# A change to a kernel

A Trainium2 kernel in raw Bass. Each change is traced through the code before it is run; then its result is given, and at the end why.

## The inputs

The reference program's inputs, by name, type and shape:

~~~text
L0_attn_x: float32 [4, 1024, 256]
L0_attn_qkv_w: float32 [768, 256]
L0_attn_qkv_b: float32 [768]
L0_attn_proj_w: float32 [256, 256]
L0_attn_proj_b: float32 [256]
L0_ffn_centroids: float32 [8, 256]
L0_ffn_ln_g: float32 [8, 256]
L0_ffn_ln_b: float32 [8, 256]
L0_ffn_w1: float32 [8, 1024, 256]
L0_ffn_b1: float32 [8, 1024]
L0_ffn_w2: float32 [8, 256, 1024]
L0_ffn_b2: float32 [8, 256]
~~~

## The kernel

This version passes the check below. Parts that the changes do not touch are left out, as marked.

~~~python
import concourse.bass as bass
from concourse import mybir
from contextlib import ExitStack
F32 = mybir.dt.float32
BF16 = mybir.dt.bfloat16
I32 = mybir.dt.int32
U32 = mybir.dt.uint32
ALU = mybir.AluOpType
ACT = mybir.ActivationFunctionType
AX = mybir.AxisListType
P = 128
BATCH, SEQ, DIM = 4, 1024, 256
HEADS, HD = 16, 16
# ... lines 14 to 18 left out
QH = 4
QB = HEADS // QH
NQ = BATCH * QB
KB = SEQ // P
# ... lines 23 to 32 left out
MROWS = 3
# ... lines 34 to 43 left out
COL_S, COL_B, COL_K, COL_GATE, COL_ID = range(DIM, DIM + 5)
# ... lines 45 to 51 left out
C_ID, C_ML, C_MR, C_LT, C_IOTA, C_RIOTA, C_IOTAP, C_BLK, C_SLOT, C_ID32, C_TRI, C_ROW, C_REST, C_END = (
    0, 128, 384, 512, 640, 648, 656, 657, 689, 728, 760, 824, 863, 865)
class Step:
    def __init__(self, const, reg=None, unroll=1):
        self.const, self.reg, self.unroll = const, reg, unroll
    def __add__(self, k):
        return Step(self.const + k, self.reg, self.unroll)
    def value(self):
        return self.const if self.reg is None else self.reg * self.unroll + self.const
    def within(self, total):
        return self.reg is not None or 0 <= self.const < total
    def ring(self, n):
        assert self.reg is None or self.unroll % n == 0
        return self.const % n
def run_steps(eng, emit, first, lo, hi, last, unroll):
    for n in range(first, lo):
        emit(Step(n))
    assert (hi - lo) % unroll == 0
    with eng.Fori(0, (hi - lo) // unroll) as reg:
        for u in range(unroll):
            emit(Step(lo + u, reg, unroll))
    for n in range(hi, last):
        emit(Step(n))
def wait(eng, sem, step, per=1, plus=0, alone=None):
    if step.reg is None:
        if per * step.const + plus > 0:
            eng.wait_ge(sem, per * step.const + plus)
    else:
        assert per * step.const + plus > 0
        eng.wait_ge(sem, step.reg * (per * step.unroll) + (per * step.const + plus))
        if alone is not None:
            eng.sem_inc(alone, 1)
def wait_dma(eng, sems, step, count=1, alone=None):
    n = len(sems)
    slot = step.ring(n)
    if step.reg is None:
        eng.wait_ge(sems[slot], 16 * count * (step.const // n + 1))
    else:
        eng.wait_ge(sems[slot], step.reg * (16 * count * step.unroll // n) + 16 * count * (step.const // n + 1))
        if alone is not None:
            eng.sem_inc(alone, 1)
def program(nc, x, x_feat, w_qkv, b_qk, b_val, w_proj, w_proj_out, b_proj, cent, w_exp, cols, b2, consts, rope, out):
    ctx = ExitStack()
    with ctx:
        def sem(name):
            return ctx.enter_context(nc.semaphore(name))
# ... lines 98 to 112 left out
        inv_d = dram("inverse_sums", [NQ, QH, SEQ], F32)
# ... lines 114 to 123 left out
        cst = ctx.enter_context(nc.sbuf_tensor("cst", [P, C_END], F32))
        ident = cst[:, C_ID:C_ID + P]
# ... lines 126 to 178 left out
        def spread_inverse(sp, Q):
# ... lines 180 to 183 left out
            sp.dma_start(inv_all[half:half + HALF, :],
                         inv_d[Q].unsqueeze(1).to_broadcast([QH, HD, SEQ])).then_inc(s_rb, 16)
        def normalize_out(eng, pair):
            eng.wait_ge(s_rb, 32 * (pair + 1))
            eng.wait_ge(s_oc, 32 * QH * (pair + 1))
            b, c = divmod(pair, DC)
            eng.tensor_tensor(o_feat[b][:, c, :], o_feat[b][:, c, :], inv_all, ALU.mult).then_inc(s_nm, 1)
# ... lines 191 to 205 left out
        def add_value_bias(dve, src):
            dve.wait_ge(s_bw, 1)
            dve.tensor_tensor(bp[:, 0:DIM], src[0:1, :], bp[:, 0:DIM], ALU.add).then_inc(s_bw, 1)
# ... lines 209 to 212 left out
        def split_bias(pool):
            pool.wait_ge(s_bw, 4)
            for j in range(NSPLIT - 1):
# ... lines 216 to 218 left out
                pool.tensor_tensor(bpp[:, NSPLIT - 1, :] if last else bp[:, :], bp[:, :], bpp[:, j, :],
                                   ALU.subtract).then_inc(s_bs, 1)
# ... lines 221 to 231 left out
        def centre_centroids(dve, src):
            dve.wait_ge(s_cs, 1)
            dve.tensor_tensor(ctc[:, :, 0:NE], ct[:, :, :], src[:, 0:NE].unsqueeze(1).to_broadcast([P, DC, NE]), ALU.subtract).then_inc(s_cc, 1)
        def keep_bias_columns(dve, src):
            dve.wait_ge(s_cs, 2)
            dve.tensor_copy(bcol[:, :], src[:, NE:NE + DC]).then_inc(s_cc, 1)
# ... lines 238 to 242 left out
        def keep_bias_logits(dve, src):
            dve.wait_ge(s_bw, 3)
            dve.tensor_copy(bp[:, DIM:DIM + NE], src[0:1, 0:NE]).then_inc(s_bw, 1)
# ... lines 246 to 250 left out
        def keep_weight_logits(act, src):
            return act.activation(wp[:, :, DIM:DIM + NE], src.rearrange("p (c n) -> p c n", c=DC), ACT.Copy)
        with nc.sbuf_tensor("q_stack", [P, RS, 2, GH * SEQ], BF16) as qs, \
                nc.sbuf_tensor("k_stack", [P, RS, 2, GH * SEQ], BF16) as ks:
            s_stk = [sem(f"stack_loaded{i}") for i in range(RS)]
            s_fix = sem("fixed_rows_preset")
            phase_project_attend(nc, x, x_feat, w_qkv, b_qk, consts, rope, parts_d, w_exp, s_w, arena, v_all, spare, cst, ident, eps,
# ... lines 258 to 267 left out
        phase_route_experts(nc, x, pay_d, load_w1, load_rows, rows, s_rl, w2s, w1b, s_w1, cols, b2, cst, ident, eps, slot_tab, col, b2r,
                            wp, bp3, ones3, xl, o_feat, arena[:, spare:NE * WCOLS], s_b3, out, gate,
                            o_late[:, 0, :], w_exp, s_late, s_nm, place_out, invert_sums, store_inverse, spread_inverse, normalize_out)
def load_stack(sp, Q, qs, ks, parts_d, s_stk, steps=range(STACK_LOADS)):
# ... lines 272 to 275 left out
    for half in range(2):
        main, extra = half * HALF, (1 - half) * HALF
        for p in range(2):
            if step in steps:
                sp.dma_start(qs[main + 2 * HD * p:main + 2 * HD * (p + 1), r, half, :],
                             rows_of(0, p, half).rearrange("a d c n -> (a d c) n").unsqueeze(1)
                             .to_broadcast([HD, 2, GH * SEQ])).then_inc(s_stk[r], 16)
# ... lines 283 to 297 left out
def phase_project_attend(nc, x, x_feat, w_qkv, b_qk, consts, rope, parts_d, w_exp, s_w, arena, v_all, spare, cst, ident, eps,
# ... lines 299 to 302 left out
    with ExitStack() as ctx:
        def sb(name, shape, dt=F32):
            return ctx.enter_context(nc.sbuf_tensor(name, shape, dt))
        def ps(name, shape, dt=F32):
            return ctx.enter_context(nc.psum_tensor(name, shape, dt))
        def sem(name):
            return ctx.enter_context(nc.semaphore(name))
# ... lines 310 to 378 left out
        def tiles_act(n):
            return sum(by_act(t) for t in range(n))
# ... lines 381 to 391 left out
        scale = float(HD) ** -0.5
# ... lines 393 to 396 left out
              for at in (spare, spare + QH * QW, spare2, spare2 + QH * QW)]
        ml = sb("B_mask_left", [P, 2, P], BF16)
        mr = sb("B_mask_right", [P, 2, HALF], BF16)
        bmx = sb("B_block_max", [P, QH, KB * KB])
        mo = sb("B_max_of_blocks", [P, QH * KB])
        mx = sb("B_mx", [P, 2, MROWS, GH * KB])
        MAXR = QH * KB * MROWS
        n0 = sb("B_n0", [MAXR, P], BF16)
        n1 = sb("B_n1", [MAXR, P], BF16)
# ... lines 406 to 411 stand in the diff
        s_ones = sem("B_masks_preset")
        s_bm = sem("B_maxima_preset")
        s_warm = sem("B_exp_ready")
        s_vone = sem("B_v_preset")
        s_full = sem("B_item_written")
# ... lines 417 to 422 stand in the diff
        s_s = sem("B_scores")
        s_e = sem("B_exp")
        s_k = sem("B_masked")
        s_pv = sem("B_pv")
        subs = [(c, kb, max(0, kb - 4 * c) * P) for c in range(2) for kb in range(4 * c + 4)]
        diag = [i for i, (c, kb, _) in enumerate(subs) if kb >= 4 * c]
        ends = [max(i for i, s in enumerate(subs) if s[0] == c) for c in range(2)]
        assert len(subs) == SUB
        banks = [[(t, 0, 4, 0)] for t in range(4, KB)]
# ... lines 432 to 445 left out
        MAXT = "maxima transposed"
        MAX_AT = 5
        ITEM_AT = (2, 6, 7, 10, 10, 15, 15, 20, 24, 24, 26, 28, 30, 32, 38, 41, 44, 44)
        PV_AT = ((3, 2), (7, 2), (12, 3), (15, 2), (20, 3), (24, 3), (24, 2), (24, 1), (38, 3), (41, 3), (44, 3), (44, 2))
        SHARE = [2 if off >= 2 * P else 1 for _, _, off in subs]
        exps = [QH // n for n in SHARE]
        exps_to = [sum(exps[:k]) for k in range(SUB + 1)]
        EXPS = exps_to[SUB]
        def score_bank(Q, s, j):
# ... lines 455 to 460 stand in the diff
        for gap in range(SUB * QH):
            plan += [(gap, MAXT)] * (gap == MAX_AT)
            plan += [(gap, item) for item in range(UNITS) if ITEM_AT[item] == gap]
        FIRST_AT = (0, 0, 0, 0, 0, 24, 24, 28, 30, 32, 38, 39, 40, 41, 42, 44, 45, 47)
        first_plan = [(0, 0), (0, MAXT)] + [(FIRST_AT[item], item) for item in range(1, UNITS)]
        ITEMS = len(plan)
        def plan_of(i):
            return first_plan if i.const == 0 else plan
        assert ITEMS == UNITS + 1
        def present(i, item):
            Q = i if item == MAXT else i + 1
            return Q if Q.within(NQ) else None
        def before(i):
            if i.reg is not None:
                i = Step(1)
            return sum(present(Step(m), e[1]) is not None for m in range(-1, i.const) for e in plan) - ITEMS * i.const
        def number(i, item):
            at = [e[1] for e in plan_of(i)].index(item)
            return before(i) + sum(present(i, e[1]) is not None for e in plan_of(i)[:at])
# ... lines 480 to 483 left out
        def x_logits(g):
            return ps_i[0][:, 1, 0:P] if g < 6 else ps_bc[:, (g - 6) * P:(g - 5) * P]
        def weight_columns():
            return ps_bc[:, 2 * P:2 * P + DC * NE]
        def ahead(i, item):
            return i.const == -1 and item < DRAIN
        def buffer(i, item):
            return ps_i[0] if ahead(i, item) else ps_i[(ITEMS * i.const + number(i, item)) % 2]
        def out_ring(Q):
# ... lines 493 to 500 stand in the diff
        def sub_at(i, k):
            return (i + -1, k + SUB - LATE) if k < LATE else (i, k - LATE)
        def steps(eng, emit):
            for n in range(NQ + 1):
                emit(Step(n))
        with nc.Block() as block:
            @block.sync
            def _(sp):
                def load_x(g):
# ... lines 510 to 530 left out
                sp.dma_start(cst[:, 0:C_ML], consts[:, 0:C_ML]).then_inc(s_cst, 16)
# ... lines 532 to 538 left out
                sp.dma_start(cst[:, C_ML:C_END], consts[:, C_ML:C_END]).then_inc(s_cr, 16)
                load_first(sp)
                sp.wait_ge(s_cr, 16)
                for h in range(NH + 1):
# ... lines 543 to 551 left out
                    if 5 <= h < 8:
                        load_stack(sp, Step(0), qs, ks, parts_d, s_stk, range(5 * (h - 5), 5 * (h - 4)))
                    if 10 <= h < 14:
                        load_stack(sp, Step(1), qs, ks, parts_d, s_stk, range(4 * (h - 10), 4 * (h - 9)))
# ... lines 556 to 565 left out
                def emit(n):
# ... lines 567 to 570 left out
                    if n.within(NQ):
                        wait(sp, s_n3, n, 1, 1)
                        for half in range(2):
                            sp.dma_start(qs[SROWS[half]:SROWS[half] + MROWS, n.ring(R), half, :],
                                         nm[half * MAXR // 2:(half + 1) * MAXR // 2, :]).then_inc(s_row, 16)
# ... lines 576 to 584 left out
                    if Q.within(NQ):
                        load(Q)
                steps(sp, emit)
                store_inverse(sp, NQ - 2)
                spread_inverse(sp, NQ - 2)
            @block.gpsimd
            def _(pool):
# ... lines 592 to 599 left out
                def part3(m):
                    pool.wait_ge(s_p2, m + 1)
                    pool.tensor_tensor(parts(m, 2), res[:, m % 2, :, :], parts(m, 1), ALU.subtract).then_inc(s_p3, 1)
                for h in range(NH):
                    for c, op in ((0, ALU.subtract), (1, ALU.add)):
# ... lines 605 to 608 left out
                for m in range(LATE_REST, NH):
                    pool.wait_ge(s_p1, m + 1)
                    pool.wait_ge(s_p3, m - 1)
                    pool.tensor_tensor(res[:, m % 2, :, :], rot[:, m % 2, :, :], parts(m, 0), ALU.subtract).then_inc(s_r1, 1)
# ... lines 613 to 615 left out
                def copy_values(Q):
                    if Q.within(NQ):
# ... lines 618 to 624 left out
                copy_values(Step(0))
                def emit(i):
# ... lines 627 to 632 left out
                    if i.const == 3:
                        pool.memset(padrow, 0.0).then_inc(s_pad0, 1)
                        pool.wait_ge(s_pad0, 1)
                        pool.tensor_copy(padrow[:, COL_ID:COL_ID + 1].bitcast(I32), cst[:, C_IOTAP:C_IOTAP + 1].bitcast(I32)).then_inc(s_pad0, 1)
                    if i.const == 14:
                        pool.wait_ge(s_pad, 16 * (NE + 1))
                    copy_values(i + 1)
                    for k in range(SUB):
                        if k == NM_AT + 1:
# ... lines 642 to 654 stand in the diff
                            normalize_out(pool, i.const // 2 - 2)
                        if Q.within(NQ) and s in diag:
                            for p in range(2):
                                wait(pool, s_e, Q, EXPS, exps_to[s] + (2 * p + 2) // SHARE[s])
                                block_p = pr[s % PR][:, p:QH:GH, 0:P]
                                pool.affine_select(out=block_p, in_=block_p, compare_op=ALU.is_ge, fill=0.0, base=0,
                                                   pattern=[[0, 2], [1, P]], channel_multiplier=-1).then_inc(s_k, 1)
                steps(pool, emit)
                pool.wait_ge(s_w, 16 * LOADED)
            @block.scalar
            def _(act):
# ... lines 666 to 671 left out
                def stats(t):
                    g, i = t // TG, t % TG
                    if g < NG and by_act(t):
# ... lines 675 to 677 left out
                        act.activation(junk[:, 0, :], xt[:, g % XR, i, :], ACT.Copy, scale=-1.0 / (HD * DIM),
                                       accum_out=mv[:, g % 2, i, 0:1]).then_inc(s_mean, 1)
                        act.wait_ge(s_mean, tiles_act(t + 1))
                        act.activation(junk[:, 1, :], xt[:, g % XR, i, :], ACT.Square, bias=mv[:, g % 2, i, 0:1],
                                       scale=1.0 / HD, accum_out=mv[:, g % 2, i, 1:2]).then_inc(s_sq, 1)
                def value(t):
# ... lines 684 to 686 left out
                    act.activation(v_all[:, t, :], ps_v[:, t % 2, :], ACT.Copy, scale=sd[:, g % 4, 1, t % TG:t % TG + 1]).then_inc(s_v, 1)
# ... lines 688 to 692 left out
                act.activation(ml[:, :, :], cst[:, C_ML:C_MR].rearrange("p (a n) -> p a n", a=2), ACT.Copy).then_inc(s_ones, 1)
                act.activation(mr[:, :, :], cst[:, C_MR:C_LT].rearrange("p (a n) -> p a n", a=2), ACT.Copy).then_inc(s_ones, 1)
                for h in range(NH + 1):
# ... lines 696 to 699 left out
                    if m >= 0:
# ... lines 701 to 703 left out
                        act.activation(parts(m, 0), rot[:, m % 2, :, :], ACT.Copy).then_inc(s_p1, 1)
# ... lines 705 to 707 left out
                    if h in X_AT:
                        g = X_AT[h]
                        act.wait_ge(s_xl, g + 1)
                        act.activation(oacc[:, g // TG, g % TG * P:(g % TG + 1) * P], x_logits(g), ACT.Copy).then_inc(s_xe, 1)
                    if h == NH - 1:
                        act.wait_ge(s_wx, 1)
                        keep_weight_logits(act, weight_columns()).then_inc(s_xe, 1)
                    if m >= 0:
                        act.wait_ge(s_r1, m + 1)
                        act.activation(parts(m, 1), res[:, m % 2, :, :], ACT.Copy).then_inc(s_p2, 1)
                    if h % 2 == 1:
                        root(h // 2 + 2)
                act.wait_ge(s_xl, NG + 1)
                act.activation(xl[:, :, :], ps_qk[0][:, :, :].rearrange("p c (t n) -> p (c t) n", n=32)[:, :, 0:NE], ACT.Copy).then_inc(s_xe, 1)
                act.activation(junk[:, 0, 0:1], eps, ACT.Exp).then_inc(s_warm, 1)
# ... lines 723 to 734 stand in the diff
                            wait(act, s_s, Q, QH * SUB, QH * s + n * (u + 1))
                            act.activation(pr[s % PR][:, h:h + 2 * n - 1:2, 0:W],
                                           ps_s[(EXPS * Q.const + exps_to[s] + u) % R][:, 0:n * W].rearrange("p (h n) -> p h n", h=n),
                                           ACT.Exp, scale=scale).then_inc(s_e, 1)
                        if s in (EVAC, ends[0] + 1 + EVAC):
                            QE, ce = (Q, 0) if s > EVAC else (Q + -1, 1)
                            if QE.within(NQ):
# ... lines 742 to 747 stand in the diff
                        for s in s_st:
                            act.wait_ge(s, 64)
                    if Q.const >= 2 and c == 0:
                        act.wait_ge(s_oc, 16 * QH * (Q.const - 1))
                        act.wait_ge(s_dc, 16 * QH * (Q.const - 1))
                    act.activation(out_ring(Q.const)[:, c * QW:(c + 1) * QW], ps_o[:, :], ACT.Copy).then_inc(s_oe, 1)
                steps(act, emit)
            @block.vector
            def _(dve):
# ... lines 757 to 777 left out
                def centre(k):
                    src = ps_v[:, 0, :] if k == 2 else ps_qk[k][:, 0, 0:DIM]
                    dve.wait_ge(s_wm, k + 1)
                    dve.tensor_tensor(wq[:, :, k * DIM:(k + 1) * DIM], wq[:, :, k * DIM:(k + 1) * DIM],
                                      src.unsqueeze(1).to_broadcast([P, DC, DIM]), ALU.subtract).then_inc(s_wc, 1)
                def normalize(g):
                    if g < NG:
                        dve.wait_ge(s_xf[g % XR], 16 * (g // XR + 1))
                        dve.wait_ge(s_bc, g + 1)
                        if g >= 2:
                            dve.wait_ge(s_qk, 4 * (g - 1))
                        dve.tensor_tensor(z[:, g % 2, :, :], xf[:, g % XR, :, :],
                                          ps_bc[:, :].unsqueeze(1).to_broadcast([P, DC, QW]), ALU.mult).then_inc(s_z, 1)
# ... lines 791 to 804 stand in the diff
                                          src[:, :, :].rearrange("p c (b n) -> p c b n", n=P),
                                          AX.X, ALU.max).then_inc(s_free, 1)
                        if item == UNITS - 1:
                            wait_free(dve, i, item)
                            dve.tensor_reduce(mo[:, :], bmx[:, :, :].rearrange("p h (t b) -> p (h t) b", t=KB),
                                              AX.X, ALU.max).then_inc(s_mc, 1)
                            wait(dve, s_mc, Q, 2, 1)
                            dve.tensor_copy(mx[:, :, :, :], mo[:, :].rearrange("p (a n) -> p a n", a=2).unsqueeze(2)
                                            .to_broadcast([P, 2, MROWS, GH * KB])).then_inc(s_mc, 1)
# ... lines 814 to 828 left out
                for h in range(NH):
                    m = h - 1
                    if h < NH:
# ... lines 832 to 835 left out
                        for k, (out, at, c, table) in enumerate(products(h)):
# ... lines 837 to 841 left out
                            dve.scalar_tensor_tensor(out=out[:, h % 2, at, :], in0=ps_qk[h % 2][:, c, :], scalar=bq[:, n:n + 1],
                                                     in1=rp[:, table, positions(h)], op0=ALU.add, op1=ALU.mult).then_inc(s_pr, 1)
# ... lines 844 to 851 left out
                    for item in AHEAD.get(h, ())[:-1]:
                        reduce_item(Step(-1), item)
                    if 0 <= m < LATE_REST:
# ... lines 855 to 857 left out
                        dve.tensor_tensor(res[:, m % 2, :, :], rot[:, m % 2, :, :], parts(m, 0), ALU.subtract).then_inc(s_r1, 1)
# ... lines 859 to 865 left out
                    for item in AHEAD.get(h, ())[-1:]:
                        reduce_item(Step(-1), item)
                for item in range(DRAIN, UNITS):
                    reduce_item(Step(-1), item)
                dve.wait_ge(s_cr, 16)
                def emit(i):
                    for _, item in plan_of(i):
                        if present(i, item) is not None:
# ... lines 874 to 876 left out
                    if i.const == NQ:
# ... lines 878 to 880 left out
            def _(pe):
                def spread(g):
                    if g < NG:
                        pe.wait_ge(s_rs, g + 1)
                        pe.wait_ge(s_z, g)
                        for t in range(TG):
                            mm = pe.transpose(ps_bc[:, t * P:(t + 1) * P], sd[:, g % 4, 1, t:t + 1].to_broadcast([P, P]), ident)
# ... lines 888 to 900 left out
                pe.wait_ge(s_wl, 16)
                def means(k):
                    dst = ps_v[:, 0, :] if k == 2 else ps_qk[k][:, 0, 0:DIM]
                    for c in range(DC):
                        mm = pe.matmul(dst, mean[:, :], wq[:, c, k * DIM:(k + 1) * DIM], start=(c == 0), stop=(c == DC - 1))
                    mm.then_inc(s_wm, 1)
                def put_item(i, item):
                    Q = present(i, item)
                    dst = buffer(i, item)
# ... lines 910 to 924 stand in the diff
                                for half in range(2):
                                    at = half * HALF
                                    pe.matmul(dst[:, half, :].rearrange("p (b m n) -> p b m n", m=2, n=HALF)[:, :, m, :],
                                              ml[at:at + HALF, m, :],
                                              mr[at:at + HALF, m, :].unsqueeze(1).to_broadcast([HALF, 4, HALF]),
                                              start=(m == 0), stop=False, tile_position=(at, 0))
                            first = 4 * (b - len(banks))
                            parts = [(first + u, first + u, 1, u) for u in range(4)]
                        else:
# ... lines 934 to 942 left out
                def put_items(i, gap):
                    for item in [e[1] for e in plan_of(i) if e[0] == gap]:
                        if present(i, item) is not None:
# ... lines 946 to 963 left out
                for h in range(NH):
# ... lines 965 to 982 left out
                    for item in AHEAD.get(h, ())[:-1]:
                        put_item(Step(-1), item)
# ... lines 985 to 993 left out
                    for item in AHEAD.get(h, ())[-1:]:
                        put_item(Step(-1), item)
# ... lines 996 to 1005 left out
                for item in range(DRAIN, UNITS):
                    put_item(Step(-1), item)
# ... lines 1008 to 1044 left out
                def emit(i):
                    for k in range(SUB):
                        Q, s = sub_at(i, k)
                        for j in range(QH):
                            put_items(i, QH * k + j)
                            for lag in [lag for gap, lag in PV_AT if gap == QH * k + j]:
                                QV, sv = (Q, s - lag) if s >= lag else (Q + -1, s + SUB - lag)
                                if QV.within(NQ):
                                    pv(QV, sv)
                            if Q.within(NQ):
                                scores(Q, s, j)
                steps(pe, emit)
def phase_route_experts(nc, x, pay_d, load_w1, load_rows, rows, s_rl, w2s, w1b, s_w1, cols, b2, cst, ident, eps, slot_tab, col, b2r,
                        wp, bp3, ones3, xl, o_feat, room, s_b3, out, gate,
                        o_last, w_exp, s_late, s_nm, place_out, invert_sums, store_inverse, spread_inverse, normalize_out):
    with ExitStack() as ctx:
        def sb(name, shape, dt=F32):
            return ctx.enter_context(nc.sbuf_tensor("C_" + name, shape, dt))
        def ps(name, shape, dt=F32):
            return ctx.enter_context(nc.psum_tensor("C_" + name, shape, dt))
        def sem(name):
            return ctx.enter_context(nc.semaphore("C_" + name))
# ... lines 1067 to 1069 left out
        starts = [sum(GROUPS[:g]) for g in range(NG + 1)]
        FIRST = GROUPS[:FIRST_GROUPS]
        FT = sum(FIRST)
# ... lines 1073 to 1153 left out
        def steps(eng, emit):
            run_steps(eng, emit, -1, RD, NSLOT - 3, NSLOT + 1, RD)
        def expert(eng, S):
            return eng.value_load(slot_tab[0:1, 0, bass.ds(S.value(), 1)], min_val=0, max_val=NE - 1)
        def expert_of(eng, S, known):
            if S.reg is not None:
                return expert(eng, S)
            if S.const not in known:
                known[S.const] = expert(eng, S)
            return known[S.const]
        def whole_table(eng, n):
            if n.const == FIRST_SLOTS - 1:
                eng.wait_ge(s_tab, 4)
        with nc.Block() as block:
            @block.sync
            def _(sp):
                for h in range(2 * NT // G):
# ... lines 1171 to 1173 left out
                    if h == 0:
                        place_out(sp, NQ - 1, o_last)
                    if h == 4:
                        store_inverse(sp, NQ - 1)
                    if h == 5:
                        spread_inverse(sp, NQ - 1)
                sp.dma_start(col[:, :, :], cols).then_inc(s_fl, 16)
                sp.dma_start(b2r[:, :], b2.partition_broadcast(P)).then_inc(s_fl, 16)
                for e in range(LOADED, NE):
                    if e == OUT_AT_WEIGHTS:
                        sp.wait_ge(s_pj, KB)
                    if e == INV_AT_WEIGHTS:
                        sp.wait_ge(s_nm, NQ // 2)
                    sp.dma_start(w2s[:, e * W2C:(e + 1) * W2C], w_exp[e][:, W1C:WCOLS]).then_inc(s_late, 16)
                sp.wait_ge(s_tab, 2)
                load_w1(sp, Step(0))
                for g in range(FIRST_GROUPS):
                    sp.wait_ge(s_sc[g], 16 * GROUPS[g])
                for S in range(2):
                    load_rows(sp, Step(S))
                load_w1(sp, Step(1))
                def rows_of(S):
                    if S.within(NSLOT):
                        if S.reg is not None or S.const >= RD:
                            wait(sp, s_res, S, 1, 1 - RD, alone=gate)
                        load_rows(sp, S)
                def emit(n):
# ... lines 1201 to 1205 left out
                    if n.reg is not None or n.const >= 0:
                        rows_of(S)
                    if S.within(NSLOT) and (S.reg is not None or S.const >= 2):
                        wait(sp, s_m1[1], n, 1, 1, alone=gate)
# ... lines 1210 to 1212 left out
            def _(pool):
                pool.tensor_copy(xr[:, :, COL_ID].bitcast(I32), cst[:, C_ID32:C_ID32 + NT].bitcast(I32)).then_inc(s_id, 1)
# ... lines 1215 to 1222 left out
                def emit(n):
                    S = n + -1
                    if S.within(NSLOT):
                        wait(pool, s_res, S, 1, 1, alone=gate)
                        wait(pool, s_ids, S, 1, 1, alone=gate)
                        if S.reg is not None or S.const >= 1:
                            wait_dma(pool, s_out, S + -1, alone=gate)
# ... lines 1230 to 1235 left out
            def _(act):
                known = {}
                def roots(g):
# ... lines 1239 to 1242 left out
                    act.activation(sd[:, 1, of(g)], mv[:, of(g), 1], ACT.Sqrt, bias=eps2[:, :], scale=1.0 + EPS).then_inc(s_sd, 1)
                def normalize(S):
                    if S.within(NSLOT):
# ... lines 1246 to 1249 left out
                        act.activation(zz[:, S.ring(2), :], row[:, 0:DIM], ACT.Identity, bias=row[:, COL_B:COL_B + 1],
                                       scale=row[:, COL_S:COL_S + 1]).then_inc(s_zz, 1)
                for w in range(NP):
                    if w == NP - 1 - RD:
                        act.wait_ge(s_tab, 2)
                    if NP - 1 - RD <= w < NP - 1:
                        expert_of(act, Step(w - (NP - 1 - RD)), known)
# ... lines 1257 to 1261 left out
                normalize(Step(0))
                def turned_rows(S):
                    if S.within(NSLOT):
# ... lines 1265 to 1267 left out
                        for c in range(DC):
                            act.activation(xT[:, S.ring(2), c, :], ps_x[:, c, :], ACT.Identity,
                                           bias=col[:, bass.ds(e1, 1), DC + c], scale=col[:, bass.ds(e1, 1), c]).then_inc(s_xt, 1)
                def emit(n):
                    whole_table(act, n)
                    S = n
                    if S.within(NSLOT):
# ... lines 1275 to 1280 left out
                    if n.reg is None and n.const == 0:
                        roots(NG - 2)
                        roots(NG - 1)
                    if n.reg is None and n.const == -1:
                        normalize(n + 2)
                    if n.reg is not None or n.const != 0:
                        turned_rows(n + 1)
                    if n.reg is None and n.const == -1:
# ... lines 1289 to 1292 left out
                    if S.within(NSLOT):
                        wait_dma(act, s_rl, S)
                        wait(act, s_res, S, 1, -1)
                        act.activation(al[:, S.ring(2), 0:1], rows[:, S.ring(RD), COL_GATE:COL_GATE + 1], ACT.Exp,
                                       scale=-1.0).then_inc(s_ex, 1)
                steps(act, emit)
            @block.vector
            def _(dve):
                known = {}
                dve.tensor_copy(lt[:, 0, :], cst[:, C_LT:C_LT + P]).then_inc(s_pre, 1)
                dve.memset(lt[:, 1, :], 1.0).then_inc(s_pre, 1)
                dve.tensor_scalar(seen[:, :], cst[:, C_IOTA:C_IOTA + NE], float(REGION), float(P), ALU.mult, ALU.add).then_inc(s_pre, 1)
# ... lines 1305 to 1309 left out
                def add(u):
# ... lines 1311 to 1314 left out
                    dve.tensor_tensor(two, ps_p[:, at:at + 2, 0:DIM], two, ALU.add).then_inc(s_x2, 1)
                    dve.tensor_tensor(xl[:, n - 1:n + 1, :], ps_p[:, at:at + 2, DIM:DIM + NE], xl[:, n - 1:n + 1, :],
                                      ALU.add).then_inc(s_lg, 1)
# ... lines 1318 to 1326 left out
                def one_hot(g):
                    r, k = g % 2, GROUPS[g]
                    riota = cst[:, C_RIOTA:C_RIOTA + NE].unsqueeze(1).to_broadcast([P, k, NE])
                    def over_experts(ap):
                        return ap.unsqueeze(2).to_broadcast([P, k, NE])
# ... lines 1332 to 1336 left out
                    dve.tensor_tensor(pick[:, 0:k, :], ge[:, 0:k, :], riota, ALU.mult).then_inc(s_tp, 1)
# ... lines 1338 to 1343 left out
                def positions(g):
# ... lines 1345 to 1347 left out
                    dve.tensor_tensor(rank[:, 0:k, :], ps_k[:, 0:k, :], seen[:, :].unsqueeze(1).to_broadcast([P, k, NE]),
                                      ALU.add).then_inc(s_rc, 1)
                    dve.wait_ge(s_rc, 3 * g + 1)
                    dve.tensor_tensor(seen[:, :], ps_k[:, G, :], seen[:, :], ALU.add).then_inc(s_sn, 1)
                    dve.tensor_tensor(mine[:, 0:k, :], rank[:, 0:k, :], hot[:, r, 0:k, :], ALU.mult).then_inc(s_rc, 1)
                    dve.wait_ge(s_rc, 3 * g + 2)
                    dve.tensor_reduce(posf[:, 0:k], mine[:, 0:k, :], AX.X, ALU.add).then_inc(s_rc, 1)
                    dve.wait_ge(s_rc, 3 * g + 3)
                    dve.tensor_copy(posi[:, of(g)], posf[:, 0:k]).then_inc(s_ps, 1)
                def row_scalars(g):
# ... lines 1358 to 1361 left out
                    dve.tensor_tensor(xr[:, of(g), COL_K], sd[:, 1, of(g)], sd[:, 2, of(g)], ALU.mult).then_inc(s_sb, 1)
                    dve.tensor_tensor(xr[:, of(g), COL_GATE], top[:, of(g)], sd[:, 2, of(g)], ALU.mult).then_inc(s_sb, 1)
                    dve.wait_ge(s_sb, 4 * g + 1)
                    dve.scalar_tensor_tensor(out=xr[:, of(g), COL_B], in0=mv[:, of(g), 0], scalar=-1.0, in1=xr[:, of(g), COL_S],
                                             op0=ALU.mult, op1=ALU.mult).then_inc(s_sb, 1)
                def totals(j, groups):
                    dve.wait_ge(s_sn, groups)
                    return dve.scalar_tensor_tensor(out=cnt[:, j, :], in0=cst[0:1, C_IOTA:C_IOTA + NE], scalar=-float(REGION),
                                                    in1=seen[0:1, :], op0=ALU.mult, op1=ALU.add)
                def blocks(j, first, count, op):
                    return dve.tensor_tensor(more[:, :, 0:count], cnt[:, j, :].unsqueeze(2).to_broadcast([1, NE, count]),
                                             cst[0:1, C_BLK + first:C_BLK + first + count].unsqueeze(1).to_broadcast([1, NE, count]), op)
                def up_to(src):
                    return dve.tensor_tensor(tri[:, :, :], src.unsqueeze(1).to_broadcast([1, NE, NE]),
                                             cst[0:1, C_TRI:C_TRI + NE * NE].rearrange("p (a b) -> p a b", a=NE), ALU.mult)
                def past(src, count):
                    return dve.tensor_tensor(tab[:, 0:count, :], cst[0:1, C_SLOT:C_SLOT + count].unsqueeze(2).to_broadcast([1, count, NE]),
                                             src.unsqueeze(1).to_broadcast([1, count, NE]), ALU.is_ge)
                def over_slots(j, i, count):
                    return dve.tensor_tensor(tab2[:, j, 0:count, :], tab[:, 0:count, :], step[:, i, :].unsqueeze(1).to_broadcast([1, count, NE]),
                                             ALU.mult)
                def first_table():
# ... lines 1384 to 1388 left out
                    dve.tensor_reduce(ns[:, 0, :], more[:, :, 0:FT], AX.X, ALU.add).then_inc(s_t1, 1)
                    dve.wait_ge(s_t1, 3)
                    up_to(ns[:, 0, :]).then_inc(s_t1, 1)
                    dve.tensor_scalar(step[:, 0, :], ns[:, 0, :], -float(P), float(REGION), ALU.mult, ALU.add).then_inc(s_t1, 1)
                    dve.wait_ge(s_t1, 4)
                    dve.tensor_reduce(ns[:, 1, :], tri[:, :, :], AX.X, ALU.add).then_inc(s_t1, 1)
# ... lines 1395 to 1397 left out
                    dve.tensor_reduce(es[:, 0, 0:F], tab[:, 0:F, :], AX.X, ALU.add).then_inc(s_t1, 1)
# ... lines 1399 to 1402 left out
                    dve.tensor_reduce(es[:, 1, 0:F], tab2[:, 0, 0:F, :], AX.X, ALU.add).then_inc(s_t1, 1)
                    dve.wait_ge(s_t1, 10)
                    dve.tensor_tensor(slot_tab[:, 1, 0:F], es[:, 1, 0:F], cst[0:1, C_ROW:C_ROW + F], ALU.add).then_inc(s_tab, 1)
                def used_slots():
# ... lines 1407 to 1410 left out
                    dve.tensor_tensor(used[:, 1:NE], step[:, 1, 1:NE], step[:, 1, 0:NE - 1], ALU.subtract).then_inc(s_t1, 1)
                    dve.wait_ge(s_t1, 13)
                    dve.tensor_scalar(tail0[:, :], used[:, 0:1], float(P), None, ALU.mult).then_inc(s_t1, 1)
                def rest_counts():
                    dve.wait_ge(s_t1, 14)
                    totals(1, NG).then_inc(s_t2, 1)
                    dve.tensor_scalar(ends[:, 0:NE], seen[0:1, :], -float(P), None, ALU.add).then_inc(s_t2, 1)
                    dve.wait_ge(s_t2, 2)
                    blocks(1, 0, NT, ALU.is_gt).then_inc(s_t2, 1)
                    dve.tensor_tensor(step[:, 1, :], ends[:, 1:NE + 1], ends[:, 0:NE], ALU.subtract).then_inc(s_t2, 1)
                    dve.wait_ge(s_t2, 3)
                    dve.tensor_reduce(ns[:, 2, :], more[:, :, :], AX.X, ALU.add).then_inc(s_t2, 1)
                    dve.wait_ge(s_t2, 5)
                    dve.tensor_tensor(ns[:, 3, :], ns[:, 2, :], used[:, 0:NE], ALU.subtract).then_inc(s_t2, 1)
                    dve.tensor_tensor(step[:, 2, :], ns[:, 2, :], used[:, 1:NE + 1], ALU.subtract).then_inc(s_t2, 1)
# ... lines 1426 to 1428 left out
                    dve.tensor_scalar(step[:, 0, :], step[:, 2, :], -float(P), float(REGION), ALU.mult, ALU.add).then_inc(s_t2, 1)
                    dve.wait_ge(s_t2, 8)
                    dve.tensor_reduce(ns[:, 1, :], tri[:, :, :], AX.X, ALU.add).then_inc(s_t2, 1)
                def rest_table():
# ... lines 1433 to 1436 left out
                    dve.tensor_reduce(es[:, 0, :], tab[:, :, :], AX.X, ALU.add).then_inc(s_t2, 1)
# ... lines 1438 to 1442 left out
                    dve.tensor_reduce(es[:, 1:3, :], tab2[:, :, :, :], AX.X, ALU.add).then_inc(s_t2, 1)
                    dve.wait_ge(s_t2, 15)
                    dve.scalar_tensor_tensor(out=es[:, 3, :], in0=es[:, 1, :], scalar=tail0[:, 0:1], in1=cst[0:1, C_ROW:C_ROW + REST],
                                             op0=ALU.add, op1=ALU.add).then_inc(s_t2, 1)
                    dve.wait_ge(s_t2, 16)
                    dve.scalar_tensor_tensor(out=slot_tab[:, 1, F:NSLOT], in0=es[:, 2, :], scalar=ends[:, 0:1], in1=es[:, 3, :],
                                             op0=ALU.add, op1=ALU.min).then_inc(s_tab, 1)
                for u in range(NP):
                    add(u)
                    if u == 2:
                        invert_sums(dve, NQ - 1)
                    if u == 7:
                        normalize_out(dve, NQ // 2 - 1)
# ... lines 1456 to 1468 left out
                    if u in (2 * FIRST_GROUPS + 2, 2 * FIRST_GROUPS + 4):
                        dve.wait_ge(s_tab, 2)
                        expert_of(dve, Step(u // 2 - FIRST_GROUPS - 1), known)
# ... lines 1472 to 1476 left out
                def tail(S):
                    if S.within(NSLOT):
                        row = rows[:, S.ring(RD), :]
                        wait(dve, s_zz, S, 1, 1)
                        dve.scalar_tensor_tensor(out=row[:, 0:DIM], in0=zz[:, S.ring(2), :], scalar=row[:, COL_K:COL_K + 1], in1=row[:, 0:DIM],
                                                 op0=ALU.mult, op1=ALU.add).then_inc(s_tl, 1)
                dve.wait_ge(s_tab, 2)
                dve.wait_ge(s_fl, 32)
                tail(Step(0))
                stats(NP - 1)
                def emit(n):
                    whole_table(dve, n)
                    S = n
                    if S.within(NSLOT):
# ... lines 1491 to 1493 left out
                        for c in range(HC, FC):
                            dve.tensor_scalar(hr[:, S.ring(2), c, :], ps_h[1][:, c - HC, :], col[:, bass.ds(e, 1), 2 * DC + c], 0.0,
                                              ALU.add, ALU.max).then_inc(s_r[1], 1)
                    if n.reg is not None or n.const >= 0:
                        tail(n + 1)
                    if n.reg is None and n.const == 0:
# ... lines 1500 to 1503 left out
                    if n.reg is None and n.const == 1:
# ... lines 1505 to 1507 left out
                    if (S.reg is not None or S.const >= 0) and S.within(NSLOT):
                        e = expert_of(dve, S, known)
                        wait(dve, s_ex, S, 1, 1)
                        dve.tensor_scalar(al[:, S.ring(2), 1:2], al[:, S.ring(2), 0:1], 1.0, None, ALU.add).then_inc(s_a, 1)
                        if S.reg is not None or S.const >= RD:
# ... lines 1513 to 1518 left out
                        dve.tensor_tensor(y[:, S.ring(2), :], ps_y[S.ring(2)], b2r[:, bass.ds(e * DIM, DIM)], ALU.add).then_inc(s_y, 1)
# ... lines 1520 to 1523 left out
                        if S.reg is not None or S.const >= 2:
                            wait_dma(dve, s_out, S + -2)
                        dve.scalar_tensor_tensor(out=res[:, S.ring(2), :], in0=y[:, S.ring(2), :], scalar=al[:, S.ring(2), 2:3],
                                                 in1=rows[:, S.ring(RD), 0:DIM],
                                                 op0=ALU.mult, op1=ALU.add).then_inc(s_res, 1)
                    if n.reg is None and n.const == 2:
                        rest_counts()
                    if n.reg is None and n.const == 3:
# ... lines 1532 to 1534 left out
            def _(pe):
                pe.wait_ge(s_b3, 16 * NSPLIT)
                known = {}
                def rank_products(g):
# ... lines 1539 to 1546 left out
                    for i in range(k):
                        mm = pe.matmul(ps_k[:, i + 1:G + 1, :], lt[:, 1, :],
                                       every[:, i, :].unsqueeze(1).to_broadcast([P, G - i, NE]), start=False, stop=(i == k - 1))
                    mm.then_inc(s_rk, 1)
                def turn_rows(S):
                    if S.within(NSLOT):
# ... lines 1553 to 1557 left out
                for w in range(NP):
                    if w == 3 * KB // 2:
                        pe.wait_ge(s_nm, NQ // 2)
# ... lines 1561 to 1563 left out
                    if w == NP - 1:
                        turn_rows(Step(0))
                    both = (2 * w, 2 * w + 1)
                    if w == NP - 1:
                        pe.wait_ge(s_tab, 2)
                        for S in range(RD - 1):
                            expert_of(pe, Step(S), known)
# ... lines 1571 to 1580 left out
                def emit(n):
                    whole_table(pe, n)
                    S = n
                    if n.reg is None and n.const == 0:
                        turn_rows(n + 1)
                    if S.within(NSLOT):
# ... lines 1587 to 1598 left out
                    if n.reg is None and 0 <= n.const < 2:
                        rank_products(NG - 2 + n.const)
                    if n.reg is not None or n.const >= 1:
                        turn_rows(n + 1)
                    S = n + -1
                    if S.within(NSLOT):
                        e = expert_of(pe, S, known)
                        r = S.ring(2)
                        if S.reg is None and S.const == 0:
# ... lines 1608 to 1618 left out
def kernel(**inputs):
# ... lines 1620 to 1643 left out
    consts[:, C_REST] = -(part >= 1).astype(np.float32)
    consts[:, C_REST + 1] = -(part >= 2).astype(np.float32)
# ... lines 1646 to 1672 left out
    args = [nc.dram_tensor("in_" + k, a.shape, mybir.dt.from_np(a.dtype), kind="ExternalInput").ap() for k, a in arrays.items()]
    out = nc.dram_tensor("out", (NTOK, DIM), F32, kind="ExternalOutput").ap()
    program(nc, *args, out)
    r = run_bass_kernel_spmd(nc, [{"in_" + k: a for k, a in arrays.items()}], core_ids=[0])
    return r.results[0]["out"].reshape(BATCH, SEQ, DIM)
~~~

## The check

Each version is built for the chip and then run in the instruction-level simulator with its race detector on. The run must end, and the outputs must be finite and agree with the reference within bounds. A version can fail by a data race, a semaphore race, a deadlock, NaN or inf, wrong values, a read of memory that it has not written, or a refusal by the build. The simulator fills memory that was never written with NaN and refuses most reads of bytes that still belong to an earlier tile.

## Change 1, to the kernel above

~~~diff
--- before.py
+++ after.py
@@ -406,6 +406,7 @@
         n2 = sb("B_n2", [MAXR, P], BF16)
         nm = sb("B_nm", [MAXR, P], BF16)
         nr = sb("B_nr", [MAXR, P])
+        ng = sb("B_negated_maxima", [MAXR, P])
         oacc = sb("B_oacc", [P, 2, QW])
         ps_s = [ps_qk[0][:, 0, :], ps_qk[0][:, 1, :], ps_qk[1][:, 0, :]]
         ps_o = ps_qk[1][:, 1, :]
@@ -417,6 +418,7 @@
         s_free = sem("B_item_read")
         s_mc = sem("B_max_combined")
         s_n1 = sem("B_max_part1")
+        s_mt = sem("B_max_rows_negated")
         s_n2 = sem("B_max_part2")
         s_n3 = sem("B_max_part3")
         s_row = sem("B_max_rows_loaded")
@@ -455,6 +457,7 @@
             W, n = QW - subs[s][2], SHARE[s]
             return ps_s[(EXPS * Q.const + exps_to[s] + j // n) % R][:, j % n * W:(j % n + 1) * W]
         EVAC = 1
+        NEG_AT = 2
         NM_AT = 1
         assert len(ITEM_AT) == UNITS and len(PV_AT) == SUB
         plan = []
@@ -493,8 +496,16 @@
             return o_late[:, 0, :] if Q % 2 else oacc[:, :, :].rearrange("p c n -> p (c n)")
         def wait_full(eng, i, item, alone=None):
             wait(eng, s_full, i, ITEMS, number(i, item) + 1, alone)
-        def wait_free(eng, i, item, alone=None):
-            wait(eng, s_free, i, ITEMS, number(i, item) + 1, alone)
+        def freed_by(i, back):
+            order = [e[1] for m in range(-1, i.const + 1) for e in plan_of(Step(m)) if present(Step(m), e[1]) is not None]
+            upto = ITEMS * i.const + number(i, back[0]) + 1 - back[1]
+            return sum(item != MAXT for item in order[:max(0, upto)]), sum(item == MAXT for item in order[:max(0, upto)])
+        def wait_free(eng, i, item, back=0):
+            items, maxima = freed_by(i, (item, back))
+            if items > 0:
+                eng.wait_ge(s_free, items)
+            if maxima > 0:
+                eng.wait_ge(s_mt, maxima)
         early_at = (1, 1, 2, 2, 14, 14)
         assert len(early_at) == LOADED
         BY_POOL = NQ // 2 - 2
@@ -642,13 +653,20 @@
                             for e in [e for e in range(LOADED) if early_at[e] == i.const]:
                                 pool.dma_start(arena[:, e * W2C:(e + 1) * W2C], w_exp[e][:, W1C:WCOLS]).then_inc(s_w, 16)
                         if k == NM_AT and i.within(NQ):
-                            wait_free(pool, i, MAXT)
+                            wait(pool, s_mt, i, 1, 1)
                             wait(pool, s_row, i, 32, 0)
+                            pool.tensor_copy(n0[:, :], ng[:, :]).then_inc(s_n2, 1)
+                            wait(pool, s_n2, i, 5, 1)
+                            pool.tensor_tensor(n2[:, :], n0[:, :], cst[0:MAXR, C_REST:C_REST + 1].to_broadcast([MAXR, P]),
+                                               ALU.mult).then_inc(s_n2, 1)
+                            wait(pool, s_n2, i, 5, 2)
+                            pool.tensor_tensor(nr[:, :], n2[:, :], ng[:, :], ALU.add).then_inc(s_n2, 1)
+                            wait(pool, s_n2, i, 5, 3)
                             pool.tensor_copy(n1[:, :], nr[:, :]).then_inc(s_n2, 1)
-                            wait(pool, s_n2, i, 2, 1)
+                            wait(pool, s_n2, i, 5, 4)
                             pool.tensor_tensor(n2[:, :], n1[:, :], cst[0:MAXR, C_REST + 1:C_REST + 2].to_broadcast([MAXR, P]),
                                                ALU.mult).then_inc(s_n2, 1)
-                            wait(pool, s_n2, i, 2, 2)
+                            wait(pool, s_n2, i, 5, 5)
                             pool.tensor_tensor(nm[:, :], n2[:, :], nr[:, :], ALU.add).then_inc(s_n3, 1)
                         Q, s = sub_at(i, k)
                         if s == 4 and i.const >= 4 and i.const % 2 == 0 and i.const // 2 - 2 < BY_POOL:
@@ -723,12 +741,16 @@
                 act.wait_ge(s_warm, 1)
                 act.wait_ge(s_p3, NH)
                 def emit(i):
+                    if i.const == 0:
+                        negate(i)
                     for k in range(SUB):
                         Q, s = sub_at(i, k)
                         if not Q.within(NQ):
                             continue
                         c, kb, off = subs[s]
                         W, n = QW - off, SHARE[s]
+                        if i.within(NQ) and k == NEG_AT and i.const > 0:
+                            negate(i)
                         wait(act, s_pv, Q, SUB, s + 1 - PR)
                         for u in range(exps[s]):
                             h = HEAD_ORDER[n * u]
@@ -742,6 +764,10 @@
                                 evac(QE, ce)
                     if i.reg is None and i.const == NQ:
                         evac(Step(NQ - 1), 1)
+                def negate(i):
+                    wait_full(act, i, MAXT)
+                    wait(act, s_n3, i, 1, 0)
+                    act.activation(ng[:, :], buffer(i, MAXT)[0:MAXR, 0, 0:P], ACT.Copy, scale=-1.0).then_inc(s_mt, 1)
                 def evac(Q, c):
                     wait(act, s_pv, Q, SUB, ends[c] + 1)
                     if Q.const == 1 and c == 0:
@@ -791,14 +817,9 @@
                 def reduce_item(i, item):
                     Q = present(i, item)
                     src = buffer(i, item)
-                    wait_full(dve, i, item)
-                    if item == MAXT:
-                        wait(dve, s_n3, i, 1, 0)
-                        dve.tensor_scalar(n0[:, :], src[0:MAXR, 0, 0:P], -1.0, None, ALU.mult).then_inc(s_n1, 1)
-                        wait(dve, s_n1, i, 1, 1)
-                        dve.scalar_tensor_tensor(out=nr[:, :], in0=n0[:, :], scalar=cst[0:MAXR, C_REST:C_REST + 1], in1=src[0:MAXR, 0, 0:P],
-                                                 op0=ALU.mult, op1=ALU.subtract).then_inc(s_free, 1)
-                    else:
+                    if item != MAXT:
+                        wait_full(dve, i, item)
+                    if item != MAXT:
                         b, g = place(item)
                         first, gap = slots[b]
                         dve.tensor_reduce(bmx[:, g:QH:GH, first:first + 3 * gap + 1:gap],
@@ -910,15 +931,15 @@
                     r = Q.ring(R)
                     if item == MAXT:
                         wait(pe, s_mc, Q, 2, 2)
-                        wait(pe, s_free, i, ITEMS, number(i, item) - 1)
+                        wait_free(pe, i, item, 2)
                         pe.transpose(dst[0:MAXR, 0, 0:P], mx[:, :, :, :].rearrange("p c j n -> p (c j n)"), ident).then_inc(s_full, 1)
                     else:
                         if item == 0:
                             wait_dma(pe, s_stk, Q, STACK_LOADS)
                         if ahead(i, item):
-                            wait(pe, s_free, i, ITEMS, number(i, item))
+                            wait_free(pe, i, item, 1)
                         else:
-                            wait(pe, s_free, i, ITEMS, number(i, item) - 1)
+                            wait_free(pe, i, item, 2)
                         b, g = place(item)
                         if item in DIAG:
                             for m in range(2):
~~~

### Trace

1. The hunks, in order.
 - Allocations: new SBUF `ng` [96, 128] F32 and new semaphore `s_mt`; `NEG_AT = 2`.
 - `freed_by` and `wait_free` split the old count on `s_free` into items (`s_free`, DVE) and maxima (`s_mt`, ACT).
 - Pool at `NM_AT` now also forms `n0`, `n2`, `nr`; `s_n2` goes from 2 to 5 per iteration.
 - ACT gains `negate(i)`, which reads the PSUM buffer of MAXT and writes `ng`. It is called at the top for i = 0 and at `k == NEG_AT` for later i.
 - DVE drops its MAXT work.
 - PE's `put_item` uses `wait_free(..., 2)` or `(..., 1)`.

2. Constants. NQ = 4·4 = 16. `subs` has 4 + 8 = 12 entries, so SUB = 12 and gaps run 0 to 47. `ITEM_AT` has 18 entries, so UNITS = 18 and ITEMS = 19. MAXR = 4·8·3 = 96. LATE is in lines left out.

3. Arithmetic on Pool. Old: nr = n0·c − src, with n0 = bf16(−src). New: ng = −src, n2 = n0·c with c equal to 0 or −1 (exact), nr = n2 + ng. The value is the same. The second `n2` write waits for `s_n2` at 5i + 4, which covers the `nr` add that read the first `n2`. Values match.

4. Is `ng` overwritten while Pool still reads it? `negate(i)` has `wait(act, s_n3, i, 1, 0)`, so the `nm` of i − 1 is complete, and that instruction waited for all five `s_n2` steps. Pool's read is behind `wait(pool, s_mt, i, 1, 1)`. Both directions are ordered. On Pool, the first write of `n0` and `n2` follows `s_row` at 32·i; those loads came after `s_n3` reached i, so the earlier readers are finished.

5. Operands. ACT may read PSUM; Pool touches only SBUF (`ng`, `n0`, `n2`, `nr`, `cst`). `ng` adds 512 bytes per partition; the total cannot be formed from the printed lines.

6. DVE lost its MAXT `wait_full` and its `s_n3` wait. Does the `mx` copy still follow the PE transpose that read `mx`? Before that copy DVE runs `wait_full(dve, i, item)` for item 17, which PE posts after MAXT of the same i; the Trainium skill's TensorE page says matmuls start and complete in program order. That hazard is closed.

7. The counts in `freed_by`. The global order is 18 items for m = −1 (indices 0 to 17), then per i: item 0, MAXT, items 1 to 17. For i = 0, item 0 has index 18 and MAXT 19. MAXT with back 2: upto = 18, so `s_free` ≥ 18 and nothing on `s_mt`. Nothing there needs ACT's loop.

8. First trip, i = 0. ACT calls `negate(0)` before any sub and waits for `s_full` ≥ 20. PE in `emit(0)` at gap 0 issues item 0 and then MAXT, so the wait is met. `s_mt` becomes 1, Pool goes on at k = 1, and the rows of Q = 0 can be loaded. `first_plan` puts items 1 to 4 at gap 0. Item 2 (index 21) has upto 20, giving `s_mt` ≥ 1, which `negate(0)` supplies without waiting for a score. This trip runs.

9. Middle trip, i = 1, on PE. `plan` now applies: item 0 at gap 2, MAXT at gap 5, item 1 at gap 6, item 2 at gap 7. Gap 7 is k = 1, j = 3. `present` gives Q = 2 for item 2, which is within 16, and `ahead` is false, so `wait_free(pe, i, item, 2)` runs.
 - `before(1)` = 18 + 19 − 19 = 18.
 - `number(1, 2)` = 18 + 3 = 21.
 - upto = 19 + 21 + 1 − 2 = 39.
 - The first 39 entries are 18 items, the 19 of i = 0, then item 0 and MAXT of i = 1.
 - So PE waits for `s_free` ≥ 37 and `s_mt` ≥ 2.

 This is the proper guard: item 2 reuses the `ps_i` buffer that MAXT of i = 1 filled.

10. Who brings `s_mt` to 2, and when? Only `negate(1)` does. For i = 1 ACT calls it at `k == NEG_AT`, that is k = 2, after the loop bodies of k = 0 and k = 1. The body of k = 1 waits `wait(act, s_s, Q, QH * SUB, QH * s + n * (u + 1))`. SHARE n is 1 or 2 and `exps[s]` = 4/n, so the last u asks for QH·s + 4: all four scores of that sub. Q is 0 or 1 whatever LATE is, so it is within range and `continue` does not skip the body.

11. Has PE issued the fourth score of k = 1 by then? In PE's `emit` each j runs `put_items(i, QH * k + j)` first, then the lagged pv calls, and `scores(Q, s, j)` last. At k = 1, j = 3, `put_items` reaches item 2 and stops at `s_mt` ≥ 2, with only j = 0, 1, 2 issued. The body of `scores` is left out, but ACT's thresholds of QH per sub and QH·SUB per Q need the j = 3 call, and `emit` is where the scores of the loop are issued.

12. The cycle: PE stands before `scores(Q, s, 3)` of k = 1, waiting for `s_mt` = 2. ACT stands in the last exp of k = 1, waiting for that score, and cannot reach `negate(1)`. Each engine takes its own stream in order, so neither passes.

13. Could anything else release it? `s_mt` has no other increment. The old code had DVE free the MAXT buffer, and DVE did not have to finish the exps of k = 1; moving that work to ACT at k = 2 creates the dependence. Pool is stuck too at k = 1 on `s_mt` ≥ 2, which is a consequence only. DVE can finish item 1, but that raises only `s_free`.

14. The remaining places: the `s_n2` waits at 5i + 1 to 5i + 5 match the increments, each semaphore that the changed code raises has one producing engine, and at i = NQ `i.within(NQ)` stops `negate`. No earlier fault appears.

15. Weighing: the data orderings and values hold, and the first iteration should complete. In the second, PE and ACT are expected to wait on each other on every schedule, whatever the hidden value of LATE. The forecast is a deadlock at i = 1, gap 7.

Verdict before the run: it deadlocks (chance of passing: 3 in 100).

### Result

The version deadlocked.

~~~text
DeadlockException: Deadlock detected!
simulate(): machine quiescent with 53 timeline(s) still parked — deadlock:
  core 0 I-202: parked on SemWait { wait: SyncWait { sync_type: semaphore, id: 184, ant_name: Some("B_max_part3"), wait_mode: sem_ge_imm, wait_value: Some(2), wait_reg: None }, receive_overhead_ns: 0 }
  core 0 I-2034: parked on SemWait { wait: SyncWait { sync_type: semaphore, id: 186, ant_name: Some("B_scores"), wait_mode: sem_ge_imm, wait_value: Some(32), wait_reg: None }, receive_overhead_ns: 8 }
  core 0 I-3961: parked on SemWait { wait: SyncWait { sync_type: semaphore, id: 178, ant_name: Some("B_item_written"), wait_mode: sem_ge_imm, wait_value: Some(41), wait_reg: None }, receive_overhead_ns: 7 }
[cut]
~~~

## Trying a fix

Steps 9 to 12 found it. `B_scores` 32 is ACT's wait for a fourth score (Q = 0, s = 7); `B_item_written` 41 = 19 + 21 + 1 is DVE waiting for item 2; `B_max_part3` 2 is likely SP. PE's line is cut. `negate(1)` must precede the exps of k = 1.

~~~diff
--- before.py
+++ after.py
@@ -458,5 +458,5 @@
             return ps_s[(EXPS * Q.const + exps_to[s] + j // n) % R][:, j % n * W:(j % n + 1) * W]
         EVAC = 1
-        NEG_AT = 2
+        NEG_AT = 1
         NM_AT = 1
         assert len(ITEM_AT) == UNITS and len(PV_AT) == SUB
~~~

`negate(i)` now follows the exps of k = 0 and needs only MAXT of gap 5 and `s_n3` of the previous trip. PE should reach gap 5 without an exp of k = 1, then find `s_mt` raised at gap 7. The earlier place could close another cycle through score banks or lagged `pv` calls in left-out lines, or a later hidden fault could show. Counts and space do not change, so passing is likely. Chance of passing: 86 in 100.

The patched version passed the check.

The run confirms that `NEG_AT = 1` breaks the cycle in the simulator; the patched version was not run on a chip. The patch cures the fault and keeps the whole change. From i = 1 on, the first exp of k = 1 now stands behind MAXT of gap 5, a wait that it did not have before. The try's "must precede the exps of k = 1" is stricter than the cycle asks: `negate(1)` need only come before the exp that waits for the fourth score. The third entry of `ITEM_AT` at 8 in place of 7 is another place, untested.

## Why change 1 failed

Each engine meets its waits in stream order, so a release has to be reachable without anything that its waiter issues only after the wait. The rule comes from the code. In the passing kernel DVE freed the MAXT buffer without waiting for the exps of k = 1. A chip would hang too; the Trainium skill's hang-debugging page lists unsatisfiable waits as a cause (not run).

The trace in hindsight. The forecast was right. Steps 9 to 12 decided it, and they hold.

Step 11 rested on the left-out body of `scores`, and LATE was hidden, though step 10 holds for any value of it. The threshold 32 settles both: s = 7 at k = 1 means LATE = 6, and the fourth score was missing. Step 13's Pool wait is supported by the parked `B_max_part3` ≥ 2. The space total in step 5 is closed for the build, since the version reached the simulator. The pass of the patched version, which moves only the call of `negate(i)`, shows that no second fault stood behind this one in the check.

To carry over. When the release of a shared buffer moves to another engine, check what that engine must finish before it reaches the release, and whether any of that is issued by the waiting engine only after its wait. Count it at the first trip that uses the ordinary schedule, not only at the special first one.
